# A change to a kernel

A Trainium2 kernel in raw Bass. Each change is traced through the code before it is run; then its result is given, and at the end why.

## The inputs

The reference program's inputs, by name, type and shape:

~~~text
x: float32 [4, 1024, 256]
ctx_1024: float32 [4, 77, 256]
mask_BxSxS2_bk1: bool [4, 1024, 77]
L0_attn_Wq: float32 [256, 256]
L0_attn_bq: float32 [256]
L0_attn_Wk: float32 [256, 256]
L0_attn_bk: float32 [256]
L0_attn_Wv: float32 [256, 256]
L0_attn_bv: float32 [256]
L0_attn_Wo: float32 [256, 256]
L0_attn_bo: float32 [256]
L0_attn_W_cross: float32 [16, 16, 16]
L0_attn_shift_weights: float32 [16, 8]
L0_attn_gate: float32 [16]
L0_xattn_Wq: float32 [256, 256]
L0_xattn_Wk: float32 [256, 256]
L0_xattn_Wv: float32 [256, 256]
L0_xattn_Wo: float32 [256, 256]
L0_ffn_w_gate: int32 [768, 256]
L0_ffn_w_up: int32 [768, 256]
L0_ffn_w_down: int32 [256, 768]
~~~

## The kernel

This version passes the check below. Parts that the changes do not touch are left out, as marked.

~~~python
from contextlib import ExitStack
import concourse.bass as bass
from concourse import mybir
F32 = mybir.dt.float32
F32R = mybir.dt.float32r
BF16 = mybir.dt.bfloat16
I32 = mybir.dt.int32
U8 = mybir.dt.uint8
ALU = mybir.AluOpType
ACT = mybir.ActivationFunctionType
AX = mybir.AxisListType.X
P = 128
NEG = -1.0e30
EPS = 1e-5
HG = 4
SLOTS = 6
Q_RUNS = ((0, 0, 3), (3, 0, 2), (5, 0, 1))
K_RUNS = ((0, 0, 3), (3, 1, 2), (5, 2, 1))
# ... lines 19 to 21 left out
def program(nc, x, ctx_t, mask_t, Wq, bq, Wk_t, bk, Wv_t, bv, Wo_t, bo, W_cross, shift_w, gate,
            xWq, xWk, xWv, xWo, gate_t, up_t, down_t, out):
    B, S, D = x.shape
    S2 = ctx_t.shape[2]
    H, HD = W_cross.shape[0], W_cross.shape[1]
    MS = shift_w.shape[1]
    HID = gate_t.shape[1]
    KT = D // P
# ... lines 30 to 32 left out
    G = B * H // HG
    GB = H // HG
    HP = P // HD
    SK = 80
# ... lines 37 to 39 left out
    VW = 2 * HD
    VC = HD + 1
    NKT = S // P
    NB = 3
    SCALE = float(HD) ** -0.5
    WSCALE = 1.0 / 127.0
    NCH = B * S // CH
    DT = S * H // P
    assert (D, HD, S, S2 <= SK, HG * VW, NCH) == (256, 16, 1024, True, P, 2 * B)
# ... lines 49 to 51 left out
    vs = dram("vs", (G, P, NKT, VC * HG), F32)
# ... lines 53 to 55 left out
    od2 = dram("od2", (G, HG, 2, HD, S), F32)
    rdn2 = dram("rdn2", (G * HG, S), F32)
# ... lines 58 to 60 left out
    with root:
# ... lines 62 to 64 left out
        def sem(name):
            return root.enter_context(nc.semaphore(name))
        def sems(name, n):
            return [sem(f"{name}{i}") for i in range(n)]
        bank = [root.enter_context(nc.psum_tensor(f"bank{i}", [P, 512], F32)) for i in range(8)]
# ... lines 70 to 89 left out
        vx = sb(root, "vx", [SK, B, H, VW])
        NSUM = J + 7
        def moments(v, s_sum, c, src, stat, mom, ve, sign=1.0):
            for j in range(J):
                nc.vector.bn_stats(stat[:, j], src[:, j]).then_inc(s_sum, 1)
# ... lines 95 to 105 left out
        def cut_products(dst, terms):
            n = 0
            for a, b in terms:
                for i, j in ((0, 0), (0, 1), (1, 0)):
                    mm = nc.tensor.matmul(dst, a[:, i], b[:, j], start=(n == 0), stop=(n == 3 * len(terms) - 1))
                    n += 1
            return mm
# ... lines 113 to 194 left out
        def qkv_sync(sp):
# ... lines 196 to 215 left out
            for dst, src in ((wo, Wo_t), (xwq, xWq), (xwo, xWo)):
                sp.dma_start(dst[:], src.rearrange("(t p) n -> p t n", p=P)).then_inc(s_later, 16)
# ... lines 218 to 245 left out
        def qkv_gpsimd(g):
# ... lines 247 to 268 left out
            nc.gpsimd.memset(vx[:], 0.0).then_inc(s_con, 1)
            g.wait_ge(s_con, 2)
            nc.gpsimd.memset(vx[0:S2, :, :, HD:VW], 1.0).then_inc(s_con, 1)
# ... lines 272 to 397 left out
        def qkv_scalar(a):
# ... lines 399 to 430 left out
            for i in range(2):
                a.wait_ge(s_cx, KT + i + 1)
                nc.scalar.activation(vx[0:S2, 2 * i:2 * i + 2, :, 0:HD],
# ... lines 434 to 462 left out
        def qkv_tensor(t):
# ... lines 464 to 471 left out
            def values(c, w):
                need(t, s_ve, 2 * (c - 1) + w + 1)
                if c == 0:
                    t.wait_ge(s_kp, 3 * KT)
                for i in range(2):
                    tok = slice((2 * w + i) * P, (2 * w + i + 1) * P)
                    m = cut_products(bank[VB[w]][:, i * D:(i + 1) * D],
                                     [(xnt[:, c % 2, :, k, tok], wv[:, :, k]) for k in range(KT)])
                m.then_inc(s_vm, 1)
# ... lines 481 to 509 left out
            for c in range(NCH):
# ... lines 511 to 522 left out
                values(c, 0)
                values(c, 1)
            t.wait_ge(s_xt, KT * NCH)
            t.wait_ge(s_r, 4 * (NCH - 1) + 1)
        def self_plan():
            mx_units, st_units, sets = [], [], []
            for half in range(2):
                for r in range(4):
                    if half:
                        mx_units += [(half, 1, r, h, 1, 0, 512, False) for h in range(HG)]
                    hb = HG // (r + 1)
                    mx_units += [(half, 2 * half, r, h, hb, half * 512, (r + 1) * P, True)
                                 for h in range(0, HG, hb)]
            for half in range(2):
                for kt in range(4 * half + 4):
                    diag = kt >= 4 * half
# ... lines 539 to 541 left out
                    first = len(st_units)
                    st_units += [(half, kt, h, hb, q0, n, diag) for h in range(0, HG, hb)]
                    sets.append((half, kt, first, len(st_units), kt == 0, kt == 4 * half + 3, q0, n, hb))
# ... lines 545 to 547 left out
        n_half = sum(1 for m in mx_units if m[0] == 0)
# ... lines 549 to 553 left out
        NMX = len(ring)
        NPS, LAG, LATE = 16, 3, 3
        MXB, STB, PVB = (0, 1, 2), (3, 4, 5), (6, 7)
        NMB, NSB = len(MXB), len(STB)
        plan, at = [], 0
        for u in range(NST):
# ... lines 560 to 565 left out
            plan += [("r", n, 1) for n in range(at, upto)]
            at = upto
# ... lines 568 to 582 left out
        NLD = 2 * len(Q_RUNS) + len(K_RUNS) + 1
# ... lines 584 to 596 left out
        def load_self(eng, g):
# ... lines 598 to 603 left out
            for slot, first, number in Q_RUNS:
                for c in range(2):
                    eng.dma_start(stq[n][HD * slot:HD * (slot + number), c],
                                  qk3[0, b, i // 2, first:first + number, :, c * 512:(c + 1) * 512]
                                  .rearrange("c (r h) s -> (c r) h s", h=HP)[:, heads]).then_inc(ld[n], 16)
            for slot, first, number in K_RUNS:
                eng.dma_start(stk[n][HD * slot:HD * (slot + number)],
                              qk3[1, b, i // 2, first:first + number]
                              .rearrange("c (r h) s -> (c r) h s", h=HP)[:, heads]).then_inc(ld[n], 16)
            eng.dma_start(va[n][:].rearrange("p n d h -> p n (d h)"), vs[g]).then_inc(ld[n], 16)
        def self_sync(sp):
            def maxima(g, c):
                sp.wait_ge(s_mxe, g * NMX + ring.index(("t", c)) + 1)
                sp.dma_start(stq[g % NB][R:RM, c].rearrange("a h q -> a (h q)"),
                             mrow[:, g % 2, c]).then_inc(md[g % 2][c], 16)
            def store(g):
                b, i = g // GB, g % GB
                sp.wait_ge(s_u, 2 * g + 2)
                for h in range(HG):
                    row = HD * (HG * (i % 2) + h)
                    sp.dma_start(oall[row:row + HD, b, i // 2],
                                 u_out[h * VW:h * VW + HD, g % 2]).then_inc(us[g % 2], 16)
                rows = S // DT * HG
                sp.dma_start(den[rows * i:rows * (i + 1), b],
                             u_out[HD:P:VW, g % 2].rearrange("a (c t) -> a c t", t=DT)).then_inc(us[g % 2], 16)
            maxima(0, 0)
            for g in range(G):
                maxima(g, 1)
                if g:
                    store(g - 1)
                    if g + NB - 1 < G:
                        sp.wait_ge(s_pv, g * NST)
                        load_self(sp, g + NB - 1)
                if g + 1 < G:
                    maxima(g + 1, 0)
# ... lines 639 to 643 left out
            store(G - 1)
# ... lines 645 to 651 left out
        def self_vector(v, first):
            def item(g, n):
                kind, m = ring[n]
                N = g * NMX + n
                src = bank[MXB[N % NMB]]
                v.wait_ge(s_mxf, N + 1)
                if kind == "t":
                    nc.vector.tensor_copy(mrow[:, g % 2, m], src[0:32, 0:P // 2].bitcast(BF16)).then_inc(s_mxe, 1)
                    return
                half, k, r, h0, hb, _, w, _ = mx_units[m]
                nc.vector.tensor_reduce(pm[:, k, h0:h0 + hb, r],
                                        src[:, 0:hb * w].rearrange("p (h w) -> p h w", h=hb),
                                        AX, ALU.max).then_inc(s_mxe, 1)
                if m == n_half - 1 or m == len(mx_units) - 1:
                    parts_of_max(g, half, N)
            def parts_of_max(g, c, N):
                v.wait_ge(s_mxe, N + 1)
# ... lines 669 to 676 left out
            if first:
# ... lines 678 to 680 left out
            for g in range(G):
                item(g, NMX - 1)
                if g + 1 < G:
# ... lines 684 to 689 left out
        def self_scalar(a):
            def outputs(g, c):
# ... lines 692 to 694 left out
                nc.scalar.activation(u_out[:, g % 2, c * 512:(c + 1) * 512], bank[PVB[c]][:],
# ... lines 696 to 698 left out
            for g in range(G):
                for u, (half, kt, h0, hb, q0, n, diag) in enumerate(st_units):
                    U = g * NST + u
# ... lines 702 to 709 left out
            outputs(G - 1, 1)
        def self_tensor(t, first):
            def maxima(g, n):
                i, N = g % NB, g * NMX + n
                kind, m = ring[n]
                dst = bank[MXB[N % NMB]]
                if n == 0:
                    t.wait_ge(ld[i], 16 * NLD * (g // NB + 1))
                need(t, s_mxe, N + 1 - NMB)
                if kind == "t":
                    t.wait_ge(s_mt, 2 * g + m + 1)
                    nc.tensor.transpose(dst[0:32, 0:P // 2].bitcast(BF16),
                                        mt[:, m].rearrange("p t m -> p (t m)"), identb[:]).then_inc(s_mxf, 1)
                    return
                half, k, r, h0, hb, k0, w, diag = mx_units[m]
                for h in range(hb):
                    mm = nc.tensor.matmul(dst[:, h * w:(h + 1) * w],
                                          stq[i][0:R, half, h0 + h, r * P:(r + 1) * P],
                                          stk[i][0:R, h0 + h, k0:k0 + w],
                                          start=(h == 0), stop=not diag, skip_group_check=True)
                if diag:
                    mm = nc.tensor.matmul(dst[:, 0:hb * w].rearrange("p (h w) -> p h w", h=hb)[:, :, w - P:w],
                                          identb[:], tri_q[:, 0:hb], start=False, stop=True, skip_group_check=True)
                mm.then_inc(s_mxf, 1)
            def scores(g, u):
                i, U = g % NB, g * NST + u
                half, kt, h0, hb, q0, n, diag = st_units[u]
                if g < NB and u == 0:
                    t.wait_ge(s_set[g], 16)
                if u == 0 or u == half_end[0]:
                    t.wait_ge(md[g % 2][half], 16 * (g // 2 + 1))
                need(t, s_ex, U + 1 - NSB)
                dst = bank[STB[U % NSB]]
                for h in range(hb):
                    mm = nc.tensor.matmul(dst[:, h * n:(h + 1) * n],
                                          stk[i][0:RM, h0 + h, kt * P:(kt + 1) * P], stq[i][0:RM, half, h0 + h, q0:q0 + n],
                                          start=(h == 0), stop=not diag, skip_group_check=True)
                if diag:
                    mm = nc.tensor.matmul(dst[:, 0:hb * n].rearrange("p (h n) -> p h n", h=hb)[:, :, 0:P],
                                          identb[:], tri_k[:, 0:hb], start=False, stop=True, skip_group_check=True)
                mm.then_inc(s_st, 1)
            def products(g, s):
                half, kt, first, end, fresh, last, q0, n, hb = sets[s]
                if fresh:
                    need(t, s_u, 2 * g + half - 1)
                t.wait_ge(s_ex, g * NST + end)
                for h in range(HG):
                    mm = nc.tensor.matmul(bank[PVB[half]][h * VW:h * VW + VC, q0:512], va[g % NB][:, kt, :, h],
                                          prob[:, (g * NST + first + h // hb) % NPS, (h % hb) * n:(h % hb + 1) * n],
                                          start=fresh, stop=last)
                mm.then_inc(s_pv, end - first)
            if first:
                for n in range(NMX - 1):
                    maxima(0, n)
# ... lines 764 to 766 left out
            for g in range(G):
                for what, which, ahead in plan:
                    if g == G - 1 and what == "s" and which in EARLY:
                        if which == min(EARLY):
                            t.wait_ge(s_mxe, G * NMX)
# ... lines 772 to 776 left out
                    elif what == "r" and g + ahead < G:
                        maxima(g + ahead, which)
            for s in range(len(sets)):
                if joint_end[s] - 1 > NST - 1 - LAG:
                    products(G - 1, s)
# ... lines 782 to 785 left out
        s_on = sem("c_on")
        s_pj = sem("c_pj")
        s_x1 = sem("c_x1_")
# ... lines 789 to 796 left out
        cs_r = sem("c_r")
# ... lines 798 to 800 left out
        OB, QB, BB, EB = (0, 1), (4, 5), (6, 7), 2
# ... lines 802 to 823 left out
        def spread(t, c, k):
# ... lines 825 to 827 left out
            need(t, s_on, n if c < N_EARLY else n - 1)
            nc.tensor.matmul(bank[EB if c < N_EARLY else BB[k]][:], sel[:, k], rd[:, b, u * CH:(u + 1) * CH],
                             start=True, stop=True).then_inc(s_bc, 1)
        def quotients(v, c, k):
# ... lines 832 to 834 left out
            nc.vector.tensor_tensor(o, bank[EB if c < N_EARLY else BB[k]][:], o, ALU.mult).then_inc(s_on, 1)
        def project2(t, c):
            t.wait_ge(s_on, KT * (c + 1))
            for w in range(2):
                need(t, s_x1, 2 * (c - 1) + w + 1)
                for i in range(2):
                    for k in range(KT):
                        mm = nc.tensor.matmul(bank[OB[w]][:, i * D:(i + 1) * D],
                                              oall[:, c // 2, k, (c % 2) * CH + (2 * w + i) * P:(c % 2) * CH + (2 * w + i + 1) * P], wo[:, k],
                                              start=(k == 0), stop=(k == KT - 1))
                mm.then_inc(s_pj, 1)
        def sums2(v, c):
            u = c % 3
            v.wait_ge(s_xb, J * (c + 1))
            for w in range(2):
                v.wait_ge(s_pj, 2 * c + w + 1)
                x_ = xres[:, c, 2 * w:2 * w + 2].rearrange("p j d -> p (j d)")
                nc.vector.tensor_tensor(x_, bank[OB[w]][:], x_, ALU.add).then_inc(s_x1, 1)
            v.wait_ge(s_x1, 2 * c + 2)
# ... lines 854 to 857 left out
            g.wait_ge(cs_sum, NSUM * (c + 1))
            need(g, cs_xn, J * (c - 2))
            nc.gpsimd.tensor_tensor(crstd[:, u], cve[:, u], mhalf[:], ALU.pow).then_inc(cs_pow, 1)
            g.wait_ge(cs_pow, c + 1)
            nc.gpsimd.tensor_tensor(cneg[:, u], cmom[:, u, 0], crstd[:, u], ALU.mult).then_inc(cs_nm, 1)
        self_early = {}
        def early(at, fn):
            self_early[at] = fn
        early(8, lambda t: spread(t, 0, 0))
        early(10, lambda t: spread(t, 0, 1))
        early(13, lambda t: project2(t, 0))
        early(15, lambda t: spread(t, 1, 0))
        early(18, lambda t: spread(t, 1, 1))
        early(22, lambda t: project2(t, 1))
        early(26, lambda t: spread(t, 2, 0))
        early(30, lambda t: spread(t, 2, 1))
        EARLY = self_early
        def mid_early_vector(v):
            for c in range(2):
                for k in range(KT):
                    quotients(v, c, k)
                sums2(v, c)
            for k in range(KT):
                quotients(v, 2, k)
        def mid_sync(sp):
            def store_queries(c, n):
                b, u = c // 2, c % 2
                sp.wait_ge(cs_lo, KT * c + n + 1)
                sp.dma_start(xq3[b, n, :, :, u * CH:(u + 1) * CH].rearrange("c p s -> p c s"),
                             cparts[:, u, n]).then_inc(cso[u], 16)
            load_keys(sp)
# ... lines 889 to 894 stand in the diff
                    load_later(sp)
                if c in (3, 4, 5):
# ... lines 897 to 902 stand in the diff
            def low(c, n):
                g.wait_ge(cs_m, KT * c + n + 1)
                nc.gpsimd.tensor_tensor(cparts[:, c % 2, n, 2], crest[:, n], cparts[:, c % 2, n, 1],
                                        ALU.subtract).then_inc(cs_lo, 1)
            power2(g, 2)
            for c in range(NCH):
                for n in range(KT):
                    low(c, n)
                if c + 3 < NCH:
                    power2(g, c + 3)
            g.wait_ge(cs_lo, KT * NCH)
        def mid_vector(v):
            def split(c, n):
                v.wait_ge(cs_hi, KT * c + n + 1)
                need(v, cs_lo, KT * (c - 1) + n + 1)
                nc.vector.scalar_tensor_tensor(crest[:, n], bank[QB[n]][:], SCALE, cparts[:, c % 2, n, 0],
                                               ALU.mult, ALU.subtract).then_inc(cs_r, 1)
            for k in range(KT):
                quotients(v, 3, k)
# ... lines 922 to 928 stand in the diff
                if c + 3 < NCH:
                    sums2(v, c + 3)
                if c == 0:
                    shares(v, B - 1)
        def mid_scalar(a):
            def normalise(c):
                a.wait_ge(cs_nm, c + 1)
                need(a, cs_tr, KT * (c - 1))
                for j in range(J):
                    nc.scalar.activation(cxn[:, c % 2, j], xres[:, c, j], ACT.Identity,
                                         scale=crstd[:, c % 3, j:j + 1],
                                         bias=cneg[:, c % 3, j:j + 1]).then_inc(cs_xn, 1)
            def turned(c):
                need(a, cs_q, KT * (c - 1))
                for k in range(KT):
                    a.wait_ge(cs_tr, KT * c + k + 1)
                    nc.scalar.activation(cxnt[:, c % 2, k], bank[TB2[k]][:], ACT.Identity).then_inc(cs_xt, 1)
            def middle(c, n):
                a.wait_ge(cs_r, KT * c + n + 1)
                nc.scalar.activation(cparts[:, c % 2, n, 1], crest[:, n], ACT.Identity).then_inc(cs_m, 1)
            normalise(0)
            normalise(1)
            turned(0)
            for c in range(NCH):
                need(a, cso[c % 2], 16 * KT * (c // 2))
                for n in range(KT):
                    a.wait_ge(cs_q, KT * c + n + 1)
                    nc.scalar.activation(cparts[:, c % 2, n, 0], bank[QB[n]][:], ACT.Identity, scale=SCALE).then_inc(cs_hi, 1)
                if c + 1 < NCH:
                    turned(c + 1)
                if c + 2 < NCH:
                    normalise(c + 2)
                for n in range(KT):
# ... lines 962 to 967 stand in the diff
                for k in range(KT):
                    need(t, cs_xt, KT * (c - 1) + k + 1)
                    for j in range(J):
                        mm = nc.tensor.transpose(bank[TB2[k]][:, j * P:(j + 1) * P],
                                                 cxn[:, c % 2, j, k * P:(k + 1) * P], ident[:])
                    mm.then_inc(cs_tr, 1)
            project2(t, 2)
            turn(0)
            t.wait_ge(s_u, 2 * G)
            for k in range(KT):
                spread(t, 3, k)
            for c in range(NCH):
                t.wait_ge(cs_xt, KT * (c + 1))
                for n in range(KT):
                    need(t, cs_r, KT * (c - 1) + n + 1)
                    for k in range(KT):
# ... lines 984 to 998 stand in the diff
        NMX2, NST2, NPS2, LAG2, AHEAD, LATE2 = len(ring2), 2 * HG, 8, 3, 2, 2
        plan2, at = [], 0
        for u in range(NST2):
            plan2.append(("s", u, 0))
            if u == LATE2:
                plan2.append(("r", NMX2 - 1, AHEAD - 1))
            plan2 += [("p", half, -1) for half in range(2) if HG * (half + 1) - 1 == NST2 + u - LAG2]
            plan2 += [("p", half, 0) for half in range(2) if HG * (half + 1) - 1 == u - LAG2]
# ... lines 1007 to 1012 stand in the diff
        s_mk = sem("d_mk")
        xs_set = sem("d_set")
        xs_mxf = sem("d_mxf")
        xs_mxe = sem("d_mxe")
        xs_cmb = sem("d_cmb")
        xs_mt = sem("d_mt")
        xmd = [sems(f"d_md{i}", 2) for i in range(2)]
        xs_st = sem("d_st")
        xs_ex = sem("d_ex")
        xs_pv = sem("d_pv")
        xs_u = sem("d_u")
        xus = sems("d_us", 2)
        s_iw = sems("d_iw", 3)
        NPC, PW = 4, KT * HID // 4
        s_ff = sem("d_ff")
        s_fl = sem("d_fl")
        def load_keys(sp):
            sp.wait_ge(s_u, 2 * G)
            for slot, first, number in K_RUNS:
                for o in range(KT):
                    sp.dma_start(xstk[HD * slot:HD * (slot + number), o * HP:(o + 1) * HP]
                                 .rearrange("p h b s -> p h (b s)"),
                                 xk3[o, first:first + number].rearrange("c (r h) s -> (c r) h s", h=HP)).then_inc(s_kx, 16)
            sp.dma_start(mku[0:S2], mask_t).then_inc(s_mu, 16)
        def load_later(sp):
            sp.wait_ge(s_pad, 2)
            sp.dma_start(mk[S2:MR].rearrange("p b s -> p (b s)").rearrange("p (n s) -> p n s", s=512),
                         ones[S2:MR, None, :].to_broadcast([MR - S2, B * S // 512, 512])).then_inc(xs_set, 16)
            sp.dma_start(xstk[R:RM].rearrange("p h b s -> p (h b s)").rearrange("p (n s) -> p n s", s=512),
                         minus[:, None, :].to_broadcast([2, H * B * SK // 512, 512])).then_inc(xs_set, 16)
        def load_weight(sp, n):
            if n == 2:
                sp.wait_ge(s_fl, NPC)
            src = (gate_t, up_t, down_t)[n]
            sp.dma_start(iw[:, n % 2].rearrange("p (t n) -> p t n", n=src.shape[1]),
                         src.rearrange("(t p) n -> p t n", p=P)).then_inc(s_iw[n], 16)
        def piece(w, j):
            return w.rearrange("p t n -> p (t n)")[:, j * PW:(j + 1) * PW]
        def ffn_weight_high(a, x):
            n, j = x // NPC, x % NPC
            a.wait_ge(s_iw[n], 16)
            i = iw[:, n % 2, j * PW:(j + 1) * PW]
            nc.scalar.activation(i.bitcast(F32), i, ACT.Identity, scale=WSCALE).then_inc(s_ff, 1)
            a.wait_ge(s_ff, 2 * x + 1)
            nc.scalar.activation(piece((wg, wu, wd)[n][:, 0], j), i.bitcast(F32), ACT.Identity).then_inc(s_ff, 1)
        def ffn_weight_low(g, x):
            n, j = x // NPC, x % NPC
            w = (wg, wu, wd)[n]
            g.wait_ge(s_ff, 2 * x + 2)
            nc.gpsimd.tensor_tensor(piece(w[:, 1], j), iw[:, n % 2, j * PW:(j + 1) * PW].bitcast(F32),
                                    piece(w[:, 0], j).bitcast(F32), ALU.subtract).then_inc(s_fl, 1)
        def masks(a):
            a.wait_ge(s_mu, 16)
            nc.scalar.activation(mk[0:S2], mku[0:S2], ACT.Identity).then_inc(s_mk, 1)
        def load_cross(sp, g):
            b, i = g // GB, g % GB
            for slot, first, number in Q_RUNS:
                for c in range(2):
                    sp.dma_start(xstq[i][HD * slot:HD * (slot + number), c],
# ... lines 1072 to 1078 stand in the diff
                             xmrow[:, g % 2, c]).then_inc(xmd[g % 2][c], 16)
# ... lines 1080 to 1089 stand in the diff
                    need(sp, xs_st, g * NST2)
                    load_cross(sp, g + GB - 1)
                if g + 1 < G:
                    maxima(g + 1, 1)
                if g:
                    store(g - 1)
                if g + AHEAD < G:
                    maxima(g + AHEAD, 0)
                if g < 2:
                    load_weight(sp, g)
                if g == 6:
                    load_weight(sp, 2)
                b = g // GB - 1
                if b >= 0 and g % GB == 1:
                    for w in range(2):
                        sp.wait_ge(xus[w], 16 * 2 * (b + 1))
                    load_den2(sp, b)
                if b >= 0 and g % GB == 2:
                    store_inverse(sp, b)
                if 7 <= g < 7 + 2 * KT:
                    load_ffn(sp, (g - 7) // KT, [(g - 7) % KT])
            store(G - 1)
        def cross_gpsimd(g):
            for x in range(3 * NPC):
                ffn_weight_low(g, x)
# ... lines 1115 to 1125 stand in the diff
                    return
                half, r = m // 4, m % 4
                nc.vector.tensor_reduce(xpm[:, half, :, r], src[:, 0:HG * SK].rearrange("p (h w) -> p h w", h=HG),
                                        AX, ALU.max).then_inc(xs_mxe, 1)
                if r == 3:
                    v.wait_ge(xs_mxe, N + 1)
                    top = xpm[:, half].rearrange("p h r -> p (h r)")
# ... lines 1133 to 1140 stand in the diff
                if g + 1 < G:
                    item(g + 1, NMX2 - 1)
                if g + AHEAD < G:
                    for n in range(NMX2 - 1):
                        item(g + AHEAD, n)
                b = g // GB - 1
                if b >= 0 and g % GB == 1:
                    inverse(v, b)
            sums3(v, 0)
            normalise3(v, 0)
        def cross_scalar(a):
            def outputs(g, c):
# ... lines 1153 to 1159 stand in the diff
                    U = g * NST2 + u
                    a.wait_ge(xs_st, U + 1)
                    need(a, xs_pv, U + 1 - NPS2)
                    nc.scalar.activation(xprob[:, U % NPS2], bank[STB[U % NSB]][0:SK, :], ACT.Exp).then_inc(xs_ex, 1)
                    if u == NST2 - 1:
                        outputs(g, 0)
                    if g and u == LAG2:
                        outputs(g - 1, 1)
# ... lines 1168 to 1178 stand in the diff
                if kind == "t":
                    t.wait_ge(xs_mt, 2 * g + m + 1)
                    nc.tensor.transpose(dst[0:32, 0:P // 2].bitcast(BF16),
                                        xmt[:, m].rearrange("p t m -> p (t m)"), identb[:]).then_inc(xs_mxf, 1)
                    return
                for h in range(HG):
                    nc.tensor.matmul(dst[:, h * SK:(h + 1) * SK], xstq[i][0:R, m // 4, h, m % 4 * P:(m % 4 + 1) * P],
                                     xstk[0:R, i * HG + h, b], start=(h == 0), stop=False, skip_group_check=True)
                nc.tensor.matmul(dst[:, 0:HG * SK], mk[:, b, m * P:(m + 1) * P], negid[:].rearrange("k h l -> k (h l)"),
                                 start=False, stop=True, skip_group_check=True).then_inc(xs_mxf, 1)
            def scores(g, u):
                i, b, U = g % GB, g // GB, g * NST2 + u
                half, h = u // HG, u % HG
                if h == 0:
                    t.wait_ge(xmd[g % 2][half], 16 * (g // 2 + 1))
                need(t, xs_ex, U + 1 - NSB)
                dst = bank[STB[U % NSB]]
                q = slice(half * 512, half * 512 + 512)
                at = (i * HG + h) * B * SK + b * SK
                cols = min(P, H * B * SK - at)
                nc.tensor.matmul(dst[0:cols, :], xstk[:].rearrange("p h b s -> p (h b s)")[0:RM, at:at + cols],
                                 xstq[i][0:RM, half, h], start=True, stop=False, skip_group_check=True)
                nc.tensor.matmul(dst[0:cols, :], negid[:].rearrange("k h l -> k (h l)")[:, 0:cols], mk[:, b, q],
                                 start=False, stop=True, skip_group_check=True).then_inc(xs_st, 1)
            def products(g, half):
                i, b = g % GB, g // GB
# ... lines 1205 to 1218 stand in the diff
                for what, which, ahead in plan2:
                    if g == G - 1 and what == "s" and which == NST2 - 3:
                        t.wait_ge(xs_mxe, G * NMX2)
                        project3(t, 0)
                    if what == "s":
                        scores(g, which)
                    elif what == "p" and g + ahead >= 0:
                        products(g + ahead, which)
                    elif what == "r" and g + ahead < G:
                        maxima(g + ahead, which)
            for half in range(2):
                if HG * (half + 1) - 1 > NST2 - 1 - LAG2:
                    products(G - 1, half)
        eld = sems("e_ld", 2)
        s_den2 = sem("e_den")
        s_rd2 = sem("e_rd")
        s_inv = sem("e_inv")
        es_on = sem("e_on")
        es_op = sem("e_op")
        es_x2 = sem("e_x2_")
        es_sum = sem("e_sum")
        es_pow = sem("e_pow")
        es_xn = sem("e_xn_")
        es_tr = sem("e_tr")
        es_xh = sem("e_xh")
        es_xt = sem("e_xt")
        es_gu = sem("e_gu")
        es_sg = sem("e_sg_")
        es_h = sem("e_h")
        es_hh = sem("e_hh")
        es_hl = sem("e_hl")
# ... lines 1250 to 1261 left out
        def load_ffn(sp, c, ks=range(KT)):
# ... lines 1263 to 1292 left out
        def project3(t, c):
            t.wait_ge(es_on, c + 1)
            for w in range(2):
                need(t, es_yo, 2 * (c - 2) + w + 1)
                for i in range(2):
                    for k in range(KT):
                        mm = nc.tensor.matmul(bank[OB[w]][:, i * D:(i + 1) * D],
                                              oin2[:, c % 2, k, (2 * w + i) * P:(2 * w + i + 1) * P], xwo[:, k],
                                              start=(k == 0), stop=(k == KT - 1))
                mm.then_inc(es_op, 1)
        def ffn_sync(sp):
            for w in range(2):
                sp.wait_ge(xus[w], 16 * (G // 2))
# ... lines 1306 to 1334 left out
        def ffn_vector(v):
# ... lines 1336 to 1352 left out
            for c in range(NCH):
# ... lines 1354 to 1368 left out
                if c == 0:
                    for w in range(2):
                        v.wait_ge(xus[w], 16 * (G // 2))
# ... lines 1372 to 1393 left out
                if more:
                    turned(c + 1)
                silu(c, HT - 1)
                if more:
                    silu(c + 1, 0)
                    silu(c + 1, 1)
        def ffn_tensor(t):
            def turn(c):
                t.wait_ge(es_xn, J * (c + 1))
                for k in range(KT):
                    need(t, es_xt, KT * (c - 1) + k + 1)
                    for j in range(J):
                        mm = nc.tensor.transpose(bank[TB2[k]][:, j * P:(j + 1) * P],
                                                 exn[:, c % 2, j, k * P:(k + 1) * P], ident[:])
                    mm.then_inc(es_tr, 1)
            def gate_up(c, h):
                if h == 0:
                    t.wait_ge(es_xt, KT * (c + 1))
                need(t, es_h, HT * c + h - 1)
                for w_, o in ((wg, 4), (wu, 5)):
                    mm = cut_products(bank[o + 2 * (h % 2)][:],
                                      [(w_[:, :, k, h * P:(h + 1) * P], exnt[:, c % 2, :, k]) for k in range(KT)])
                mm.then_inc(es_gu, 1)
            def down(c):
                t.wait_ge(es_hl, HT * (c + 1))
                if c + 1 < NCH:
                    t.wait_ge(es_x2, 2 * (c + 1) + 2)
                for w in range(2):
                    for i in range(2):
                        tok = slice((2 * w + i) * P, (2 * w + i + 1) * P)
                        mm = cut_products(bank[OB[w]][:, i * D:(i + 1) * D],
                                          [(ht[:, c % 2, :, h, tok], wd[:, :, h]) for h in range(HT)])
                    mm.then_inc(es_y, 1)
            t.wait_ge(s_fl, 3 * NPC)
            turn(0)
            gate_up(0, 0)
            gate_up(0, 1)
            for c in range(NCH):
                more = c + 1 < NCH
                if more:
                    project3(t, c + 1)
                for h in range(2, HT - 1):
                    gate_up(c, h)
                if more:
                    turn(c + 1)
                gate_up(c, HT - 1)
                if more:
                    gate_up(c + 1, 0)
                    gate_up(c + 1, 1)
                down(c)
        qkv.close()
        keep = root.enter_context(ExitStack())
        oall = sb(keep, "oall", [P, B, KT, S])
        rd = sb(keep, "rd", [3 * H, B, S], BF16)
        den = sb(keep, "den", [P, B, DT])
        r3 = sb(keep, "r3", [P, 2, 3, DT], BF16)
        cstat = sb(keep, "c_stat", [P, 3, J, 6])
        cmom = sb(keep, "c_mom", [P, 3, 6, J])
        cve = sb(keep, "c_ve", [P, 3, J])
        crstd = sb(keep, "c_rstd", [P, 3, J])
        cneg = sb(keep, "c_neg", [P, 3, J])
        self_left = root.enter_context(ExitStack())
        place_self(self_left, NB - 2)
        prob = sb(self_left, "prob", [P, NPS, 512])
        u_out = sb(self_left, "u_out", [P, 2, S])
        self_left.close()
        self_right.close()
        mid_only = root.enter_context(ExitStack())
# ... lines 1462 to 1477 left out
        ffn_left = root.enter_context(ExitStack())
        oin2 = sb(ffn_left, "oin2", [P, 2, KT, CH])
        din2 = sb(ffn_left, "din2", [P, 2, KT, CH])
        den2 = sb(ffn_left, "den2", [P, B, DT])
        estat = sb(ffn_left, "e_stat", [P, 2, J, 6])
        emom = sb(ffn_left, "e_mom", [P, 2, 6, J])
        eve = sb(ffn_left, "e_ve", [P, 2, J])
        erstd = sb(ffn_left, "e_rstd", [P, 2, J])
        exn = sb(ffn_left, "e_xn", [P, 2, J, D])
        wg = sb(ffn_left, "wg", [P, 2, KT, HID], F32R)
        wu = sb(ffn_left, "wu", [P, 2, KT, HID], F32R)
        wd = sb(ffn_left, "wd", [P, 2, HT, D], F32R)
        cross_left = root.enter_context(ExitStack())
        xu = sb(cross_left, "xu", [P, 2, S])
        iw = sb(cross_left, "iw", [P, 2, KT * HID], I32)
        xprob = sb(cross_left, "xprob", [SK, NPS2, 512])
        xstq.append(sb(cross_left, f"xstq{GB - 1}", [P, 2, HG, 512], BF16))
        cross_left.close()
        cross.close()
        last = root.enter_context(ExitStack())
        yo = sb(last, "e_yo", [P, 2, J, D])
        exnt = sb(last, "e_xnt", [P, 2, 2, KT, CH], F32R)
        sg = sb(last, "e_sg", [P, 2, CH])
        hf = sb(last, "e_hf", [P, 2, CH])
        ht = sb(last, "e_ht", [P, 2, 2, HT, CH], F32R)
        with nc.Block() as block:
            @block.sync
            def _(sp):
                qkv_sync(sp)
                barrier(sp, 1)
# ... lines 1508 to 1516 stand in the diff
            def _(g):
                qkv_gpsimd(g)
                barrier(g, 1)
                self_gpsimd(g)
                mid_gpsimd(g)
                barrier(g, 2)
                cross_gpsimd(g)
                ffn_gpsimd(g)
                barrier(g, 3)
            @block.vector
            def _(v):
                qkv_vector(v)
                arrive(v)
                self_vector(v, True)
                v.wait_ge(s_phase, 5)
# ... lines 1532 to 1540 stand in the diff
            def _(a):
                qkv_scalar(a)
                barrier(a, 1)
                self_scalar(a)
                mid_scalar(a)
                barrier(a, 2)
                cross_scalar(a)
                ffn_scalar(a)
                barrier(a, 3)
            @block.tensor
            def _(t):
                qkv_tensor(t)
                arrive(t)
                self_tensor(t, True)
                t.wait_ge(s_phase, 5)
# ... lines 1556 to 1564 stand in the diff
    import numpy as np
    import concourse.bacc as bacc
    from concourse.bass_utils import run_bass_kernel_spmd
    given = {name: np.asarray(a) for name, a in inputs.items()}
    hd = given["L0_attn_W_cross"].shape[1]
    def rows_first(w):
        a = w.reshape(w.shape[:-1] + (-1, P // hd, hd))
        return np.swapaxes(a, -1, -2).reshape(w.shape)
    laid = [
        ("x", given["x"]),
        ("ctx_t", given["ctx_1024"].transpose(2, 0, 1)),
        ("mask_t", given["mask_BxSxS2_bk1"].transpose(2, 0, 1)),
        ("Wq", given["L0_attn_Wq"]),
        ("bq", given["L0_attn_bq"]),
        ("Wk_t", rows_first(given["L0_attn_Wk"].T)),
        ("bk", rows_first(given["L0_attn_bk"])),
        ("Wv_t", given["L0_attn_Wv"].T),
        ("bv", given["L0_attn_bv"]),
        ("Wo_t", given["L0_attn_Wo"].T),
        ("bo", given["L0_attn_bo"]),
        ("W_cross", given["L0_attn_W_cross"]),
        ("shift_w", given["L0_attn_shift_weights"]),
        ("gate", given["L0_attn_gate"]),
        ("xWq", rows_first(given["L0_xattn_Wq"])),
        ("xWk", rows_first(given["L0_xattn_Wk"])),
        ("xWv", given["L0_xattn_Wv"]),
        ("xWo", given["L0_xattn_Wo"]),
        ("gate_t", given["L0_ffn_w_gate"].T),
        ("up_t", given["L0_ffn_w_up"].T),
        ("down_t", given["L0_ffn_w_down"].T),
    ]
# ... lines 1596 to 1605 left out
~~~

## The check

Each version is built for the chip and then run in the instruction-level simulator with its race detector on. The run must end, and the outputs must be finite and agree with the reference within bounds. A version can fail by a data race, a semaphore race, a deadlock, NaN or inf, wrong values, a read of memory that it has not written, or a refusal by the build. The simulator fills memory that was never written with NaN and refuses most reads of bytes that still belong to an earlier tile. The race detector takes semaphore waits and drains, with what follows from them, as order. Queue order serves between TensorE's matmuls and transposes, except in the row-tile case below; on another engine it does not order a compute instruction's write after an earlier compute instruction's read, whatever the distance. It also counts as data races, when nothing orders them, two engines on one PSUM bank and 32-partition quadrant, reads included; two matmuls from different row tiles of one tiling mode into one bank and quadrant; and two Pool instructions in which different Q7 cores both read or both write the same 16 partitions, the cores being counted from each operand's start partition. A wait on an engine's compute instruction covers its earlier compute instructions. Most reads of SBUF or PSUM bytes last written under another tensor's name are refused, padding included.

## Change 1, to the kernel above

~~~diff
--- before.py
+++ after.py
@@ -889,6 +889,8 @@
             for c in range(NCH):
                 for n in range(KT):
                     store_queries(c, n)
+                if c == NCH - 2:
+                    cross_sync(sp, 0)
                 if c == 0:
                     store_shares(sp, B - 1)
                     load_shares(sp, B - 1)
@@ -897,6 +899,8 @@
                     for w in range(2):
                         sp.wait_ge(cso[w], 16 * KT)
                     load_cross(sp, c - 3)
+            cross_sync(sp, 1)
+            cross_sync(sp, 2)
             for w in range(2):
                 sp.wait_ge(cso[w], 16 * KT * B)
         def mid_gpsimd(g):
@@ -922,7 +926,9 @@
             sums2(v, 2)
             for c in range(NCH):
                 for n in range(KT):
+                    lead_vector(v, c, n)
                     split(c, n)
+                lead_vector(v, c, KT)
                 if c + 4 < NCH:
                     for k in range(KT):
                         quotients(v, c + 4, k)
@@ -962,6 +968,12 @@
                     middle(c, n)
                 if c == 2:
                     masks(a)
+        def lead_vector(v, c, n):
+            if (c, n) in LEAD_AT:
+                cross_vector(v, lead_range(c, n))
+        def lead_tensor(t, c, n):
+            if (c, n) in LEAD_AT:
+                cross_tensor(t, lead_range(c, n))
         def mid_tensor(t):
             def turn(c):
                 t.wait_ge(cs_xn, J * (c + 1))
@@ -984,15 +996,16 @@
                         mm = nc.tensor.matmul(bank[QB[n]][:], xwq[:, k, n * P:(n + 1) * P], cxnt[:, c % 2, k],
                                               start=(k == 0), stop=(k == KT - 1))
                     mm.then_inc(cs_q, 1)
+                    lead_tensor(t, c, n)
                 if c + 4 < NCH:
                     for k in range(KT):
                         spread(t, c + 4, k)
                 if c + 1 < NCH:
                     turn(c + 1)
+                lead_tensor(t, c, KT)
                 if c + 3 < NCH:
                     project2(t, c + 3)
             t.wait_ge(cs_xt, KT * NCH)
-            t.wait_ge(cs_r, KT * NCH)
         ring2 = [("m", i) for i in range(8)]
         ring2.insert(6, ("t", 0))
         ring2.append(("t", 1))
@@ -1007,6 +1020,12 @@
             upto = max(0, u + 1 - LATE2) * (NMX2 - 1) // (NST2 - LATE2)
             plan2 += [("r", n, AHEAD) for n in range(at, upto)]
             at = upto
+        XMXB, XPVB = (0, 1, 6), (2, 7)
+        LEAD_AT = {(NCH - 3, KT): 3, (NCH - 2, 0): 2, (NCH - 2, 1): 2, (NCH - 2, KT): 3, (NCH - 1, 0): 3}
+        def lead_range(c, n):
+            at = sum(LEAD_AT[k] for k in sorted(LEAD_AT) if k < (c, n))
+            return range(at, at + LEAD_AT.get((c, n), 0))
+        N_LEAD = sum(LEAD_AT.values())
         xld = sems("d_ld", GB)
         s_kx = sem("d_kx")
         s_mu = sem("d_mu")
@@ -1072,7 +1091,7 @@
                                  xq3[b, i // 2, first:first + number, :, c * 512:(c + 1) * 512]
                                  .rearrange("c (r h) s -> (c r) h s", h=HP)
                                  [:, HG * (i % 2):HG * (i % 2 + 1)]).then_inc(xld[i], 16)
-        def cross_sync(sp, first):
+        def cross_sync(sp, step):
             def maxima(g, c):
                 sp.wait_ge(xs_mxe, g * NMX2 + ring2.index(("t", c)) + 1)
                 sp.dma_start(xstq[g % GB][R:RM, c].rearrange("a h q -> a (h q)"),
@@ -1080,10 +1099,8 @@
             def store(g):
                 sp.wait_ge(xs_u, 2 * g + 2)
                 sp.dma_start(od2[g:g + 1].rearrange("a h w r t -> (a h w r) t"), xu[:, g % 2]).then_inc(xus[g % 2], 16)
-            if first:
-                maxima(0, 0)
-                maxima(0, 1)
-                maxima(1, 0)
+            if step < 3:
+                maxima(step // 2, step % 2)
                 return
             for g in range(G):
                 if g + GB - 1 < G:
@@ -1115,11 +1132,11 @@
             for c in range(2):
                 quotients3(g, c)
             power3(g, 0)
-        def cross_vector(v, first):
+        def cross_vector(v, some):
             def item(g, n):
                 kind, m = ring2[n]
                 N = g * NMX2 + n
-                src = bank[MXB[N % NMB]]
+                src = bank[XMXB[N % NMB]]
                 v.wait_ge(xs_mxf, N + 1)
                 if kind == "t":
                     nc.vector.tensor_copy(xmrow[:, g % 2, m], src[0:32, 0:P // 2].bitcast(BF16)).then_inc(xs_mxe, 1)
@@ -1133,8 +1150,8 @@
                     nc.vector.tensor_copy(xmt[:, half, 0], top).then_inc(xs_cmb, 1)
                     v.wait_ge(xs_cmb, 2 * g + half + 1)
                     nc.vector.tensor_tensor(xmt[:, half, 1], top, xmt[:, half, 0], ALU.subtract).then_inc(xs_mt, 1)
-            if first:
-                for n in range(AHEAD * NMX2 - 1):
+            if some:
+                for n in some:
                     item(n // NMX2, n % NMX2)
                 return
             for g in range(G):
@@ -1153,7 +1170,7 @@
                 if c == 0:
                     need(a, xus[g % 2], 16 * (g // 2))
                 a.wait_ge(xs_pv, g * NST2 + HG * (c + 1))
-                nc.scalar.activation(xu[:, g % 2, c * 512:(c + 1) * 512], bank[PVB[c]][:],
+                nc.scalar.activation(xu[:, g % 2, c * 512:(c + 1) * 512], bank[XPVB[c]][:],
                                      ACT.Identity).then_inc(xs_u, 1)
             for g in range(G):
                 for u in range(NST2):
@@ -1168,11 +1185,11 @@
                     if u == NST2 - 2 and 1 <= g <= 3 * NPC:
                         ffn_weight_high(a, g - 1)
             outputs(G - 1, 1)
-        def cross_tensor(t, first):
+        def cross_tensor(t, some):
             def maxima(g, n):
                 i, b, N = g % GB, g // GB, g * NMX2 + n
                 kind, m = ring2[n]
-                dst = bank[MXB[N % NMB]]
+                dst = bank[XMXB[N % NMB]]
                 if n == 0:
                     t.wait_ge(xld[i], 32 * len(Q_RUNS) * (b + 1))
                 need(t, xs_mxe, N + 1 - NMB)
@@ -1205,14 +1222,17 @@
                 need(t, xs_u, 2 * g + half - 1)
                 t.wait_ge(xs_ex, g * NST2 + HG * (half + 1))
                 for h in range(HG):
-                    mm = nc.tensor.matmul(bank[PVB[half]][h * VW:(h + 1) * VW, :], vx[:, b, i * HG + h],
+                    mm = nc.tensor.matmul(bank[XPVB[half]][h * VW:(h + 1) * VW, :], vx[:, b, i * HG + h],
                                           xprob[:, (g * NST2 + half * HG + h) % NPS2], start=True, stop=True)
                 mm.then_inc(xs_pv, HG)
-            if first:
-                t.wait_ge(s_kx, 16 * KT * len(K_RUNS))
-                t.wait_ge(s_mk, 1)
-                t.wait_ge(xs_set, 32)
-                for n in range(AHEAD * NMX2 - 1):
+            if some:
+                if some[0] == 0:
+                    t.wait_ge(s_kx, 16 * KT * len(K_RUNS))
+                    t.wait_ge(s_mk, 1)
+                    t.wait_ge(xs_set, 32)
+                    t.wait_ge(s_x1, 2 * NCH)
+                    t.wait_ge(s_on, KT * NCH)
+                for n in some:
                     maxima(n // NMX2, n % NMX2)
                 return
             for g in range(G):
@@ -1508,9 +1528,8 @@
                 self_sync(sp)
                 mid_sync(sp)
                 arrive(sp)
-                cross_sync(sp, True)
                 sp.wait_ge(s_phase, 10)
-                cross_sync(sp, False)
+                cross_sync(sp, 3)
                 ffn_sync(sp)
                 barrier(sp, 3)
             @block.gpsimd
@@ -1532,9 +1551,9 @@
                 self_vector(v, False)
                 mid_vector(v)
                 arrive(v)
-                cross_vector(v, True)
+                cross_vector(v, range(N_LEAD, AHEAD * NMX2 - 1))
                 v.wait_ge(s_phase, 10)
-                cross_vector(v, False)
+                cross_vector(v, None)
                 ffn_vector(v)
                 barrier(v, 3)
             @block.scalar
@@ -1556,9 +1575,9 @@
                 self_tensor(t, False)
                 mid_tensor(t)
                 arrive(t)
-                cross_tensor(t, True)
+                cross_tensor(t, range(N_LEAD, AHEAD * NMX2 - 1))
                 t.wait_ge(s_phase, 10)
-                cross_tensor(t, False)
+                cross_tensor(t, None)
                 ffn_tensor(t)
                 barrier(t, 3)
 def kernel(**inputs):
~~~

### Trace

1. The diff, hunk by hunk.
- `mid_sync`: `cross_sync(sp, 0)` after the stores of c = NCH-2; steps 1 and 2 after the loop. Touches `xs_mxe`, `xmrow`, `xstq[..][R:RM]`, `xmd`.
- `mid_vector`: `lead_vector` before each `split` and after both.
- New `lead_vector`, `lead_tensor`.
- `mid_tensor`: `lead_tensor` calls; `t.wait_ge(cs_r, KT * NCH)` removed.
- New `XMXB = (0, 1, 6)`, `XPVB = (2, 7)`, `LEAD_AT`, `lead_range`, `N_LEAD`.
- `cross_sync`: `first` becomes `step`.
- `cross_vector`: bank tuple, and a range in place of the flag.
- `cross_scalar.outputs`: reads `bank[XPVB[c]]`, formerly 6 and 7.
- `cross_tensor`: maxima to `XMXB`, products to `XPVB`; added waits on `s_x1` and `s_on`.
- Block bodies: the remaining range after `arrive`.

2. Sizes. D = 256 and P = 128 give KT = 2; H = 16, HG = 4, GB = 4. NCH = 2B and G = 4B. The printed `g == 6`, `load_ffn` up to g = 10 and `1 <= g <= 3 * NPC` = 12 suit B = 4: NCH = 8, G = 16. `ring2` is m0..m5, t0, m6, m7, t1, so NMX2 = 10. `LEAD_AT` gives (5,2): 0-2; (6,0): 3,4; (6,1): 5,6; (6,2): 7-9; (7,0): 10-12. N_LEAD = 13, and 13..18 follow `arrive`, making 19 = `AHEAD * NMX2 - 1`. Every item occurs once, in the same order on both engines.

3. Can the lead items deadlock? At (5,2) TensorE waits for `s_x1` 16 and `s_on` 16. VectorE reaches `sums2(v, 7)` at c = 4 and `quotients(v, 7, k)` at c = 3, both before its own `lead_vector(5, 2)`; TensorE issued `project2(7)` at c = 4 and `spread(7)` at c = 3. `s_mk` comes from `masks(a)` at c = 2. `xld[0]` needs 32*3 = 96, and `load_cross(0)` makes 6 DMAs of 16 at sync's c = 3. The condition over `load_later` is partly left out; it stands ahead of the c in (3,4,5) branch.
At (6,1), t0 (n = 6) waits for `xs_mt` 1, raised by item 3 (m3, r = 3) in VectorE's (6,0) batch. Item 6 needs `xs_mxf` 7, issued by TensorE after query (6,1), whose `cs_r` need is 12, complete at c = 5. At (6,2), t1 waits for `xs_mt` 2 from item 8; n = 9 needs `xs_mxe` 7, already due. At (7,0), `xs_mxe` needs 8 to 10, all supplied by batch (6,2). No cycle appears.

4. Can sync's placement hang? Step 0 waits for `xs_mxe` 7 (item 6), step 1 for 10 (item 9), step 2 for 10+6+1 = 17 (item 16). Item 16 runs after `arrive(v)` and `arrive(t)` but before either waits for phase 10. Sync arrives later and the other two need nothing of it for items 13-18. Scalar at c = 7 needs `cso[1]` 16*2*3 = 96, from chunks 1, 3 and 5, stored before step 0. Closed.

5. Do lead writes to banks 0, 1 and 6 meet old readers? Banks 0 and 1 were read by `sums2`, bank 6 by `quotients`; the two new waits are the full totals (2*8 and 2*8), so all those reads are complete. The self-phase output reads of bank 6 precede `t.wait_ge(s_u, 2 * G)`. Closed by `t.wait_ge(s_x1, 2 * NCH)` and `t.wait_ge(s_on, KT * NCH)`.

6. What did the removed `cs_r` wait guard? Banks 4 and 5, read by `split` and by scalar's high part. Leads do not write them. `scores` does, only after phase 10; scalar arrives there after `middle(7, 1)`, which waits for `cs_r` 16. That in turn follows `cs_hi` 16. Closed.

7. Within the cross phase, bank 2 is first written by `products(0, 0)`. Its mid readers were `turned`, and `t.wait_ge(cs_xt, KT * NCH)` remains. Bank 7's mid reader is covered by `s_on`. From group to group, `need(t, xs_u, 2 * g + half - 1)` with half 0 asks for 2g-1, which includes `outputs(g-1, 0)`, number 2g-1. With half 1 it asks for 2g, `outputs(g-1, 1)`. Both are correct for the renamed banks.

8. The exit from the cross phase. Which later user takes bank 2? `ffn_tensor.turn(0)` writes `bank[TB2[k]]`. The definition of TB2 is left out, but the uses fix it: in `mid_tensor`, `turn(0)` is issued before the `s_u` wait, so TB2 avoids 6 and 7, whose self outputs are still being read; QB is 4,5 and live together with it; OB is 0,1, and `project2` is still being evacuated beside `turn`. Banks 2 and 3 remain, agreeing with `gate_up` over 4..7 and `OB` in the FFN. The question is what orders `turn(0)` after scalar's read of bank 2 in `outputs(G-1, 0)`.

9. Last group, g = 15. Scalar, u = 7: exp U = 127 raises `xs_ex` to 128, then `outputs(15, 0)` reads bank 2 and raises `xs_u` to 31, then after the loop `outputs(15, 1)` gives 32. TensorE: `products(15, 0)` inside the plan at u = 6; `products(15, 1)` after it, needing `xs_u` 2*15+1-1 = 30 and `xs_ex` 128. Then `t.wait_ge(s_fl, 3 * NPC)`, served from weight pieces converted at g = 1..12, and `turn(0)`: `es_xn` >= J; `need(t, es_xt, KT * -1 + k + 1)` asks for nothing positive. The `xs_ex` wait covers scalar instructions up to exp 127; the output read is the next one and is not covered. `xs_u` 31 is never asked for.

10. Does `es_xn` bring that order indirectly? It comes from `normalise3(v, 0)` after `sums3(v, 0)`, fed by `project3(t, 0)`, placed before `scores(15, 5)` and waiting only for `es_on` and `xs_mxe`. Pool's share is `quotients3` and `power3` for chunk 0, data of batch 0, whose stores were finished long before. The printed `v.wait_ge(xus[w], 16 * (G // 2))` stands inside `ffn_vector`'s loop, after `normalise3`. The bodies of `sums3` and `normalise3` are left out; `exn` sits in `ffn_left`, beside rather than over `xu`, so it calls for no wait on it. No printed edge orders it.

11. The former banks were covered at this point: bank 2 was a maxima bank, closed by `t.wait_ge(xs_mxe, G * NMX2)`; bank 3 was read by exp U = 126, closed by `xs_ex` 128. Output banks 6 and 7 were first rewritten by `gate_up(0, 1)`, behind `es_xt`, after the turned data. Moving the output to bank 2 put its reader in front of `turn(0)`. The Trainium skill's PSUM page says that a TensorE write with a ScalarE access on one bank and quadrant must be semaphore-guarded by bank, and that an overlap is an error. Here the transposes can also overwrite columns of half 0 before they are copied.

12. Other exits: bank 6 in `gate_up(0, 1)` follows the same `xs_mxe` total. Bank 7 was an output bank before as well. `project3(0)` on banks 0 and 1 follows all maxima reads. These add no fault.

13. Weighing: the lead schedule, counts and mid-phase banks close. The remaining fault is the unordered pair `outputs(G-1, 0)` reading bank 2 and `turn(0)` writing it, found with a happens-before detector. The reservation is the hidden text of `normalise3` and TB2. The forecast is a data race on PSUM bank 2 at the entry to the FFN.

Verdict before the run: it fails with a data race (chance of passing: 22 in 100).

### Result

The version failed with a data race.

~~~text
PsumBankConflict: PSUM bank conflict (core 0): PE WRITE(bank2) and the earlier Activation READ(bank2) both use PSUM bank 2, partitions 0-31, and nothing orders them: the earlier instruction is Activation instruction #1041 and engine PE is only synchronized with Activation instructions through #1040.
Prior Instruction I-7176 : ACT Activation wait:S[d_pv]>=124 out=[dt.float32@xu_set+1024:[[2048, 128], [1, 512]]] in=[dt.float32@bank2_set:[[512, 128], [1, 512]], 0, 1, 0] func=ActivationFunctionType.Identity  update:S[d_u]++1
Current Instruction I-14280 :  PE Matmult wait:S[e_xn_]>=4 out=[dt.float32@bank2_set:[[512, 128], [1, 128]]] in=[dt.float32@ident_set:[[128, 128], [1, 128]], dt.float32@e_xn_set:[[2048, 128], [1, 128]]] start_tensor_calc=True stop_tensor_calc=True is_transpose=True tile_size=(128, 128) tile_position=(0, 0) 
~~~

## Trying a fix

Steps 8 to 11 found this fault. Activation #1041, with `d_pv` >= 124 = 15*8+4, is `outputs(15, 0)`; #1040 is the last `exp`. The `e_xn_` >= 4 matmul is `turn(0)`. PE needs the `xs_u` total before it, which also covers bank 7.

~~~diff
--- before.py
+++ after.py
@@ -1446,4 +1446,5 @@
                     mm.then_inc(es_y, 1)
             t.wait_ge(s_fl, 3 * NPC)
+            t.wait_ge(xs_u, 2 * G)
             turn(0)
             gate_up(0, 0)
~~~

`xs_u` reaches 2*G = 32 only when both last outputs have read banks 2 and 7, so `turn(0)` and everything after it on TensorE follows them. No deadlock is added: `outputs(15, 1)` needs `xs_pv` 128, whose products TensorE has already issued, and no printed step makes it wait for FFN work. The full total leaves no uncounted increment. A second fault hidden later in the FFN is possible but unlikely, since its other banks keep their printed guards. Chance of passing: 91 in 100.

The patched version passed the check.

The run confirms that a wait on `xs_u` before `turn(0)` removes the conflict and brings no deadlock; the patched version was not run on a chip. It cures the fault with more order than needed. "PE needs the `xs_u` total" is false: `2 * G - 1` = 31 at the same place already covers the bank 2 read. Bank 7 would then rest on the order behind `es_xt` that served the passing kernel, whose producers are left out. Waiting for 32 gives up the overlap of `turn(0)` with `outputs(15, 1)`. The change's leads and banks stay.

## Why change 1 failed

The deciding rule is on the Trainium skill's PSUM page: two engines on one bank and quadrant need a semaphore between them. In the passing kernel bank 2 was a maxima bank at this point, closed by `t.wait_ge(xs_mxe, G * NMX2)`. A chip can be harmed: an overlap raises `PSUM_COLLISION` and can corrupt the read, and an early transpose overwrites half 0 of the last group. How often the timing allows it was not measured.

The trace in hindsight. The forecast was right, by the right cause. Step 9 decided it: the wait on `xs_ex` stops one ScalarE instruction short, and no wait asks for `xs_u` 31.

Step 3 has one false sentence: the condition over `load_later` is not left out. The first hunk prints `if c == 0:` with `store_shares` and `load_shares`, and `load_later(sp)` follows them at the same depth, so it runs at c = 0, well before the first lead; the conclusion stands.

Step 10 names chunk 0 alone. Pool also runs `quotients3` for c = 1 before `power3(g, 0)`; that chunk is of batch 0 too, so the conclusion stands.

Step 8 inferred `TB2`, and step 10 left the bodies of `sums3` and `normalise3` open; the message settles bank 2 for k = 0 and the missing order. B = 4 in step 2 was a guess from printed bounds, and the count in the message confirms it. Step 11's cover of banks 6 and 7 "behind `es_xt`" rests on left-out producers; in the patched version the wait for 32 covers bank 7 in any case. The pass of the patched version bears out that no second fault was left for the checker.

To carry over. When a change gives a PSUM bank a new reader in one phase, find the first writer of that bank in the next phase and check that its waits, directly or through other engines, reach the last such read, not merely the instruction before it on the same engine.
